# A change to a kernel

A Trainium2 kernel in raw Bass. Each change is traced through the code before it is run; then its result is given, and at the end why.

## The inputs

From the reference program:

~~~python
kernel_name = 'mk_adaln_attn_ffn_d2_seqx_r8_f7a60d'
~~~

The reference program's inputs, by name, type and shape:

~~~text
x: float32 [8, 256, 128]
condB_zX: float32 [8]
condB_zY: float32 [8]
condB_zR: float32 [8]
itok_B_0_7: int32 [8]
itok_B_0_2: int32 [8]
L0_attn_in_proj_w: float32 [4, 512, 128]
L0_attn_conv_w: float32 [4, 256, 4]
L0_attn_conv_b: float32 [4, 256]
L0_attn_x_proj_w: float32 [4, 40, 256]
L0_attn_dt_proj_w: float32 [4, 256, 8]
L0_attn_dt_proj_b: float32 [4, 256]
L0_attn_A_log: float32 [4, 256, 16]
L0_attn_D_skip: float32 [4, 256]
L0_attn_out_proj_w: float32 [4, 128, 256]
L0_attn_ln_g: float32 [128]
L0_attn_ln_b: float32 [128]
L0_cond2_W1: float32 [128, 512]
L0_cond2_b1: float32 [512]
L0_cond2_W2: float32 [512, 96]
L0_cond2_b2: float32 [96]
L0_cond2_We: float32 [8, 512, 32]
L0_cond2_be: float32 [8, 32]
L0_ffn_gate_kernel: float32 [128, 8]
L0_ffn_w0: float32 [8, 128, 512]
L0_ffn_w1: float32 [8, 128, 512]
L0_ffn_wo: float32 [8, 512, 128]
L1_cond_W1: float32 [128, 32]
L1_cond_b1: float32 [32]
L1_cond_v: float32 [32]
L1_attn_w_kv_down: float32 [128, 128]
L1_attn_w_kv_up: float32 [128, 2048]
L1_attn_w_q: float32 [128, 1024]
L1_attn_w_out: float32 [1024, 128]
L1_cond2_weight: float32 [8, 128, 128]
L1_cond2_bias: float32 [8, 128]
L1_ffn_w1: float32 [512, 128]
L1_ffn_w2: float32 [128, 512]
~~~

## The kernel

This version passes the check below. Parts that the changes do not touch are left out, as marked.

~~~python
from contextlib import ExitStack
import concourse.bass as bass
from concourse import mybir
F32 = mybir.dt.float32
BF16 = mybir.dt.bfloat16
I32 = mybir.dt.int32
U32 = mybir.dt.uint32
ALU = mybir.AluOpType
ACT = mybir.ActivationFunctionType
AX_X = mybir.AxisListType.X
P = 128
B, S, D = 8, 256, 128
TOK = B * S
NT = TOK // P
HALVES = 2
NS = 16
RANK = 8
TAPS = 4
LAYERS = 4
PAIR = 2 * S
NPAIR = B // 2
SLOTS = LAYERS * NPAIR
LN_EPS = 1e-5
BIG = 1.0e30
FF = 512
FC = FF // P
NE = 8
MC = 96
NH, HS = 16, 64
HD = NH * HS
SCALE = HS ** -0.5
TRI = 3 * P
ROUND = 1.5 * 2 ** 23
RT, RT_DIFF = 18, 12
XPN = 3 * 2 * NS + RANK
BC3 = 3 * 2 * NS
FC_TAP = 0
FC_Z = TAPS * 2 * P
FC_XP = FC_Z + 2 * P
FC_DTB = FC_XP + HALVES * XPN
FC_CB = FC_DTB + HALVES
FC_END = FC_CB + HALVES
SC_D = 0
SC_OUT = HALVES * P
SC_END = SC_OUT + HALVES * P
def wait(eng, sem, value):
    if isinstance(value, int) and value <= 0:
        return
    eng.wait_ge(sem, value)
def program(nc, io, stop_after=None):
    with ExitStack() as ctx:
        def sb(name, shape, dt=F32):
            return ctx.enter_context(nc.sbuf_tensor(name, shape, dt))
        def pb(name, shape, dt=F32):
            return ctx.enter_context(nc.psum_tensor(name, shape, dt))
        sems = {}
        def sem(name):
            if name not in sems:
                sems[name] = ctx.enter_context(nc.semaphore(name))
            return sems[name]
# ... lines 61 to 63 left out
        ps_Y = banks[:, 5, :].rearrange("p (a l) -> p a l", a=2)
        ps_F = [banks[:, 6 + i, :] for i in range(2)]
        ident = sb("ident", [P, P])
        mean_w = sb("mean_w", [P, P])
        ypad = sb("ypad", [P, B, S + 2])
        xs = sb("xs", [P, TOK])
        zb = sb("zb", [P, 3, B])
        lng = sb("lng", [P, 1])
# ... lines 72 to 77 left out
        wF = sb("wF", [P, FC_END])
        wS = sb("wS", [P, SC_END])
# ... lines 80 to 82 left out
        xm = [sb(f"xm{i}", [P, HALVES, PAIR]) for i in range(2)]
# ... lines 84 to 86 left out
        bc = [sb(f"bc{i}", [BC3, PAIR], BF16) for i in range(2)]
        xc = sb("xc", [P, PAIR])
        rstd = sb("rstd", [P, PAIR])
        xn = sb("xn", [P, 2, S + TAPS - 1])
        xh = sb("xh", [P, HALVES, PAIR])
# ... lines 92 to 99 left out
        dt8 = rstd[BC3:BC3 + RANK, :]
# ... lines 101 to 109 left out
        scrF = nc.dram_tensor("scrF", [LAYERS, P, FC_END], F32).ap()
        scrS = nc.dram_tensor("scrS", [LAYERS, P, SC_END], F32).ap()
        out_tok = io["out"].rearrange("b (c p) f -> p (b c) f", p=P)
        x_tok = io["x"].rearrange("b (c p) f -> p (b c) f", p=P)
        def layer_of(ap, L):
            return ap[bass.ds(L, 1)].rearrange("l p n -> (l p) n")
        a_h0, a_h1, a_h2, a_h3, a_dA0, a_dA1, a_Cb0, a_Cb1 = (
            t[:, :, :].rearrange("p a b -> p (a b)") for t in (*h, *dA, *Cb))
        def carve(area, *widths):
            at, got = 0, []
            for w in widths:
                got.append(area[:, at:at + w])
                at += w
            assert at <= area.shape[1], (at, area.shape)
            return got
        def fold(ap, a):
            return ap.rearrange("p (a b) -> p a b", a=a)
# ... lines 127 to 152 left out
        V = fold(V_, 2)
        qT, kT = (fold(t, 8) for t in carve(a_h2, 8 * S, 8 * S))
        Pr = carve(a_h3, *[TRI] * 4)
        PT = carve(a_dA0, *[TRI] * 4)
        sums, inv, negm = (t.rearrange("p (a b) -> p a b", a=2) for t in (ssum, sinv, smx))
# ... lines 158 to 178 left out
        def bank(k, n=512):
            return banks[:, k, 0:n]
        DONE_R = ("res", SLOTS + NPAIR)
        class Chain:
            def __init__(self, e, name, base=0):
                self.e, self.name, self.base, self.k = e, name, base, 0
            def __call__(self, ins):
                self.k += 1
                ins.then_inc(sem(self.name), 1)
            def sync(self):
                self.e.wait_ge(sem(self.name), self.base + self.k)
        def tail_sync(e):
            e.wait_ge(sem(DONE_R[0]), DONE_R[1])
            def dma(dst, src, name):
                e.dma_start(dst, src).then_inc(sem(name), 16)
# ... lines 194 to 211 left out
            def expert(x, k):
                a0, a1, ao = ex[k]
                dma(a0, layer_of(io["L0_ffn_w0"], x), f"ex{k}")
                dma(a1, layer_of(io["L0_ffn_w1"], x), f"ex{k}")
                dma(ao, io["L0_ffn_wo"][bass.ds(x, 1)].rearrange("a (c p) o -> p (a c) o", p=P), f"ex{k}")
# ... lines 217 to 238 left out
            def conditioned(b, q):
                sid = e.value_load(ids[0:1, bass.ds(b, 1)], min_val=0, max_val=NE - 1)
                e.wait_ge(sem("f_c"), b + 7)
                dma(fcw[q], layer_of(io["cw"], sid), f"cw{q}")
                dma(fcb[q], bass.AP(io["L1_cond2_bias"].tensor, sid * P, [[0, P], [1, P]]), f"cw{q}")
            def result(b, q):
                e.wait_ge(sem("f_o"), 2 * b + 6)
                dma(out_tok[:, bass.ds(b * 2, 2), :], fo[q], "out")
# ... lines 247 to 268 left out
        def tail_tensor(e):
# ... lines 270 to 283 left out
            def up(b, q):
                wait(e, sem("gelu"), 4 * b - 4)
                for c in range(FC):
                    m = e.matmul(fold(banks[:, 2 * q + c // 2, :], 2)[:, c % 2, :], mW1[:, c * P:(c + 1) * P],
                                 xs[:, bass.ds(b * S, S)], start=True, stop=True)
                m.then_inc(sem("up"), 1)
            def down(b, j, q):
                e.wait_ge(sem("gelu"), 4 * b + 4)
                e.wait_ge(sem(f"we{q}"), 32 * j + 32)
                e.wait_ge(sem("rT"), b + 7)
                for c in range(FC):
                    m = e.matmul(bank(4 + q, S), mWcat[q][:, c, :], mH[q][:, c, :], start=(c == 0), stop=(c == 3))
                m.then_inc(sem("dn"), 1)
# ... lines 297 to 312 left out
            def ex_up(G, g, k):
                for c in range(FC):
                    X = G * 4 + c
                    wait(e, sem("mo_int"), X - 1)
                    for w in range(2):
                        m = e.matmul(bank(2 * (c % 2) + w), ex[k][w][:, c * P:(c + 1) * P],
                                     rT[:, g * 512:(g + 1) * 512], start=True, stop=True)
                    m.then_inc(sem("mo_up"), 1)
            def ex_down(G, g, k):
                e.wait_ge(sem("mo_int"), 4 * G + 4)
                wait(e, sem("mo_acc"), 4 * G - 4)
                for j in range(4):
                    for c in range(FC):
                        m = e.matmul(bank(6 + g % 2)[:, j * P:(j + 1) * P], inter[g % 2][:, c, j * P:(j + 1) * P],
                                     ex[k][2][:, c, :], start=(c == 0), stop=(c == 3))
                m.then_inc(sem("mo_dn"), 1)
            def ex_body(j, first):
                for k in range(2):
                    e.wait_ge(sem(f"ex{k}"), 48 * j + 48)
                    for g in range(4):
                        G = j * 8 + k * 4 + g
                        ex_up(G, g, k)
                        if not (first and k == 0 and g == 0):
                            ex_down(G - 1, (g - 1) % 4, k if g else 1 - k)
# ... lines 337 to 376 left out
            def qk_bank(dst, w, rhs, c):
                for i in range(2):
                    m = e.matmul(fold(banks[:, dst, :], 2)[:, i, :], w[:, (c + i) * P:(c + i + 1) * P], rhs,
                                 start=True, stop=True)
                return m
            def scores(b, hp):
                wait(e, sem("P"), (16 * b + 2 * hp - 2) if hp >= 2 else 0)
# ... lines 384 to 393 left out
            def turn(b, hd):
                e.wait_ge(sem("P"), 16 * b + hd + 1)
                if hd >= 2:
                    e.wait_ge(sem("PT"), 16 * b + hd - 1)
                for k in range(3):
                    m = e.transpose(bank(4 + hd % 2)[:, k * P:(k + 1) * P], Pr[hd % 4][:, k * P:(k + 1) * P], ident[:])
                m.then_inc(sem("PT_ps"), 1)
            def values(b, hp):
                if hp == 4:
                    e.wait_ge(sem("att_y"), 4 * b + 2)
                for hd in (2 * hp, 2 * hp + 1):
                    e.wait_ge(sem("PT"), 16 * b + hd + 1)
                    c = (hd % 8) * HS
                    pt, v = PT[hd % 4], hd * HS
                    e.matmul(bank(6)[:, c:c + HS], pt[:, 0:P], V[:, 0, v:v + HS], start=True, stop=True)
                    e.matmul(bank(7)[:, c:c + HS], pt[:, P:2 * P], V[:, 0, v:v + HS], start=True, stop=False)
                    m = e.matmul(bank(7)[:, c:c + HS], pt[:, 2 * P:3 * P], V[:, 1, v:v + HS], start=False, stop=True)
                m.then_inc(sem("av"), 1)
# ... lines 412 to 493 left out
        def tail_scalar(e):
# ... lines 495 to 505 left out
            def gelu(b, q):
                e.wait_ge(sem("up"), b + 1)
                wait(e, sem("dn"), b - 1)
                for c in range(FC):
                    e.activation(mH[q][:, c, :], fold(banks[:, 2 * q + c // 2, :], 2)[:, c % 2, :], ACT.Gelu,
                                 bias=mB1[:, c:c + 1]).then_inc(sem("gelu"), 1)
# ... lines 512 to 519 left out
            def silu(G, first):
                for c in range(FC):
                    X = G * 4 + c
                    e.wait_ge(sem("mo_up"), X + 1)
                    if not (first and c < 2):
                        e.wait_ge(sem("mo_int"), X - 1)
                    e.activation(sil[c % 2], bank(2 * (c % 2)), ACT.Silu).then_inc(sem("mo_sil"), 1)
# ... lines 527 to 571 left out
                        m.then_inc(sem("P"), 1)
# ... lines 573 to 583 left out
        def tail_vector(e):
# ... lines 585 to 608 left out
            def each(ap):
                return ap.unsqueeze(2).to_broadcast([P, NT, NE])
            iota = io_.unsqueeze(1).to_broadcast([P, NT, NE])
            def top(m, oh):
                r(e.tensor_reduce(m, lg, AX_X, ALU.max)); r.sync()
                r(e.tensor_tensor(tmp, lg, each(m), ALU.is_equal)); r.sync()
                r(e.scalar_tensor_tensor(out=tmp, in0=tmp, scalar=-100.0, in1=iota, op0=ALU.mult, op1=ALU.add)); r.sync()
                r(e.tensor_reduce(i1, tmp, AX_X, ALU.min)); r.sync()
                r(e.tensor_tensor(oh, tmp, each(i1), ALU.is_equal)); r.sync()
# ... lines 618 to 633 left out
            def ex_mul(G, g):
                for c in range(FC):
                    e.wait_ge(sem("mo_sil"), G * 4 + c + 1)
                    e.tensor_tensor(inter[g % 2][:, c, :], sil[c % 2], bank(2 * (c % 2) + 1), ALU.mult
                                    ).then_inc(sem("mo_int"), 1)
            def ex_acc(G, g, x):
                e.wait_ge(sem("mo_dn"), G + 1)
                for j in range(4):
                    t = 4 * g + j
                    e.scalar_tensor_tensor(out=xt[:, t, :], in0=bank(6 + g % 2)[:, j * P:(j + 1) * P],
                                           scalar=oh1[:, t, bass.ds(x, 1)], in1=xt[:, t, :], op0=ALU.mult, op1=ALU.add
                                           ).then_inc(sem("mo_acc"), 1)
            def ex_body(j, first):
                for k in range(2):
                    for g in range(4):
                        G = j * 8 + k * 4 + g
                        ex_mul(G, g)
                        if not (first and k == 0 and g == 0):
                            ex_acc(G - 1, (g - 1) % 4, j * 2 + k - (0 if g else 1))
# ... lines 653 to 703 left out
                def maxima(hp):
                    e.wait_ge(sem("S2_ps"), 8 * b + hp + 1)
                    lo = 2 * (hp % 2)
                    for jc in range(2):
                        c0, n = (0, P) if jc == 0 else (P, 2 * P)
                        m = e.tensor_reduce(smx2[:, jc, 2 * hp:2 * hp + 2], banks[:, lo:lo + 2, c0:c0 + n], AX_X, ALU.max)
                        m.then_inc(sem("smax"), 1)
                    e.wait_ge(sem("smax"), 16 * b + 2 * hp + 2)
                    e.tensor_scalar(negm[:, :, 2 * hp:2 * hp + 2], smx2[:, :, 2 * hp:2 * hp + 2], -SCALE, None, ALU.mult
                                    ).then_inc(sem("negm"), 1)
                def turned(hd):
                    e.wait_ge(sem("PT_ps"), 16 * b + hd + 1)
                    if hd >= 4:
                        e.wait_ge(sem("av"), 8 * b + hd // 2 - 1)
                    e.tensor_copy(PT[hd % 4], bank(4 + hd % 2, TRI)).then_inc(sem("PT"), 1)
                def finish(half):
                    e.wait_ge(sem("av"), 8 * b + 4 * half + 4)
                    hs = slice(8 * half, 8 * half + 8)
                    e.reciprocal(inv[:, :, hs], sums[:, :, hs]).then_inc(sem("inv"), 1)
                    e.wait_ge(sem("inv"), 2 * b + half + 1)
                    for jc in range(2):
                        e.tensor_tensor(y[:, jc, half * 512:(half + 1) * 512].rearrange("p (h d) -> p h d", h=8),
                                        bank(6 + jc).rearrange("p (h d) -> p h d", h=8),
                                        inv[:, jc, hs].unsqueeze(2).to_broadcast([P, 8, HS]), ALU.mult
                                        ).then_inc(sem("att_y"), 1)
# ... lines 729 to 759 left out
            def quantise(m, src, tmp_t, dst, row):
                m(e.tensor_reduce(fr[:, 2, :], src, AX_X, ALU.max, apply_absolute_value=True)); m.sync()
                m(e.tensor_scalar(fr[:, 2, :], fr[:, 2, :], LN_EPS, None, ALU.max)); m.sync()
                m(e.reciprocal(fr[:, 3, :], fr[:, 2, :]))
                m(e.tensor_scalar(fr[:, row, :], fr[:, 2, :], fsm[:, 14 + (row != 1):15 + (row != 1)], None, ALU.mult)); m.sync()
                m(e.tensor_scalar(fr[:, 3, :], fr[:, 3, :], 127.0, None, ALU.mult)); m.sync()
                for t in range(2):
                    m(e.tensor_scalar(tmp_t[:, t, :], src[:, t, :], fr[:, 3, t:t + 1], ROUND, ALU.mult, ALU.add))
                m.sync()
                m(e.tensor_scalar(tmp_t, tmp_t, -ROUND, 127.0, ALU.add, ALU.min)); m.sync()
                e.tensor_scalar(dst, tmp_t, -128.0, None, ALU.max).then_inc(sem("f_q" if row == 1 else "f_q2"), 1)
# ... lines 771 to 793 left out
        def _(e):
# ... lines 795 to 800 left out
            def prepare(L):
                e.wait_ge(sem("scr"), 32 * L + 32)
                e.dma_start(raw_in, layer_of(io["in_w"], L)).then_inc(sem("raw"), 16)
                e.dma_start(raw_cw, bass.AP(io["conv_w"].tensor, L * (TAPS * 2 * P), [[0, P], [1, TAPS * 2 * P]])
                            ).then_inc(sem("raw"), 16)
                e.dma_start(bunF[:, FC_Z:FC_CB], layer_of(io["zxp_w"], L)).then_inc(sem("raw"), 16)
                e.dma_start(raw_out, layer_of(io["out_w"], L)).then_inc(sem("raw"), 16)
                e.dma_start(raw_sm, layer_of(io["small"], L)).then_inc(sem("raw"), 16)
                e.wait_ge(sem("bun"), 5 * L + 5)
                e.dma_start(layer_of(scrF, L), bunF).then_inc(sem("scr"), 16)
                e.dma_start(layer_of(scrS, L), bunS).then_inc(sem("scr"), 16)
            def load(L):
                wait(e, sem("dt"), L * (2 * NPAIR))
                wait(e, sem("dt_ps"), L * (2 * NPAIR))
                e.dma_start(wF[:], layer_of(scrF, L)).then_inc(sem("wF"), 16)
                e.dma_start(wdt[BC3:BC3 + RANK, :], layer_of(io["dt_w"], L)).then_inc(sem("wF"), 16)
                wait(e, sem("o_ps"), L * NPAIR)
                e.dma_start(wS[:], layer_of(scrS, L)).then_inc(sem("wS"), 16)
            e.sem_inc(sem("scr"), 32)
            with e.Fori(0, LAYERS) as L:
# ... lines 821 to 827 left out
        def _(e):
            count = [0]
            def const(ins):
                count[0] += 1
                ins.then_inc(sem("const"), 1)
                e.wait_ge(sem("const"), count[0])
            def diagonal(t, value, base, cols):
                const(e.affine_select(out=t, in_=t, compare_op=ALU.not_equal, fill=value, base=base,
                                      pattern=cols, channel_multiplier=1))
# ... lines 837 to 842 left out
            diagonal(tri[:, 0:1], 2.0, -1, [[0, 1]])
            diagonal(tri[:, P - 1:P], 2.0, 2 - P, [[0, 1]])
            const(e.memset(mean_w[:], 1.0 / P))
            const(e.memset(eps[:], LN_EPS))
            const(e.memset(xn[:, :, 0:TAPS - 1], 0.0))
            for part in range(3):
                if part == 0:
# ... lines 850 to 854 left out
            def slot(p, q):
                for i in range(2):
                    n = 2 * p + i
                    for half in range(HALVES):
                        hb = h[2 * i + half]
                        e.wait_ge(sem("scan"), 2 * n + half + 1)
                        e.wait_ge(sem("C"), 8 * n + 8)
                        e.tensor_tensor(hb[:], hb[:], Cb[i][:], ALU.mult).then_inc(sem("hC"), 1)
            with e.Fori(0, SLOTS) as p:
                slot(p, 0)
            tail_gpsimd(e)
        def cols(t):
            c = (t % NPAIR) * PAIR
            return bass.ds(c, PAIR)
        def pe_mean(e, t, q):
            e.wait_ge(sem("res"), t + 1)
            wait(e, sem("dt"), 2 * t)
            e.matmul(ps_F[0][:], mean_w[:], xs[:, cols(t)], start=True, stop=True).then_inc(sem("mean"), 1)
        def dve_center(e, t, q):
            e.wait_ge(sem("mean"), t + 1)
            e.tensor_tensor(xc[:], xs[:, cols(t)], ps_F[0][:], ALU.subtract).then_inc(sem("xc"), 1)
        def act_square(e, t, q):
            e.wait_ge(sem("xc"), t + 1)
            e.activation(rstd[:], xc[:], ACT.Square).then_inc(sem("sq"), 1)
        def pe_var(e, t, q):
            e.wait_ge(sem("sq"), t + 1)
            e.matmul(ps_F[1][:], mean_w[:], rstd[:], start=True, stop=True).then_inc(sem("var"), 1)
        def act_rstd(e, t, q):
            e.wait_ge(sem("var"), t + 1)
            e.activation(rstd[:], ps_F[1][:], ACT.Ln, bias=eps[:, 0:1]).then_inc(sem("lnv"), 1)
            e.wait_ge(sem("lnv"), t + 1)
            e.activation(rstd[:], rstd[:], ACT.Exp, scale=-0.5).then_inc(sem("rstd"), 1)
        def dve_norm(e, t, q):
            e.wait_ge(sem("rstd"), t + 1)
            e.scalar_tensor_tensor(out=xc[:], in0=xc[:], scalar=lng[:, 0:1], in1=rstd[:],
                                   op0=ALU.mult, op1=ALU.mult).then_inc(sem("xg"), 1)
            e.wait_ge(sem("xg"), t + 1)
            e.tensor_scalar(xn[:, :, TAPS - 1:], xc[:].rearrange("p (b l) -> p b l", b=2), lnb[:, 0:1], None,
                            ALU.add).then_inc(sem("xn"), 1)
        def pe_conv(e, t, q):
            e.wait_ge(sem("xn"), t + 1)
            e.wait_ge(sem("wF"), 32 * (t // NPAIR) + 32)
            for half in range(HALVES):
                for k in range(TAPS):
                    m = e.matmul(ps_F[half][:].rearrange("p (b l) -> p b l", b=2),
                                 wF[:, FC_TAP + k * 2 * P + half * P:FC_TAP + k * 2 * P + (half + 1) * P],
                                 xn[:, :, k:k + S], start=(k == 0), stop=(k == TAPS - 1))
                m.then_inc(sem("conv"), 1)
        def dve_xh(e, t, q):
            for half in range(HALVES):
                e.wait_ge(sem("conv"), 2 * t + half + 1)
                e.tensor_scalar(xh[:, half, :], ps_F[half][:], wF[:, FC_CB + half:FC_CB + half + 1], None,
                                ALU.add).then_inc(sem("xh"), 1)
        def act_th(e, t, q):
            e.wait_ge(sem("xh"), 2 * t + 2)
            e.activation(th[:], xh[:], ACT.Tanh).then_inc(sem("th"), 1)
        def dve_xm(e, t, q):
            e.wait_ge(sem("th"), t + 1)
            e.scalar_tensor_tensor(out=xm[q][:], in0=th[:], scalar=1.0, in1=xh[:],
                                   op0=ALU.add, op1=ALU.mult).then_inc(sem("xm"), 1)
        def pe_z(e, t, q):
            for half in range(HALVES):
                e.wait_ge(sem("xh"), 2 * t + half + 1)
                c = FC_Z + half * P
                e.matmul(ps_F[half][:].rearrange("p (b l) -> p b l", b=2), wF[:, c:c + P],
                         xn[:, :, TAPS - 1:], start=True, stop=True).then_inc(sem("z_ps"), 1)
        def act_zt(e, t, q):
            e.wait_ge(sem("xm"), t + 1)
            for half in range(HALVES):
                e.wait_ge(sem("z_ps"), 2 * t + half + 1)
                e.activation(th[:, half, :], ps_F[half][:], ACT.Tanh, scale=0.5).then_inc(sem("zt"), 1)
        def dve_zs(e, t, q):
            for half in range(HALVES):
                e.wait_ge(sem("zt"), 2 * t + half + 1)
                e.scalar_tensor_tensor(out=zs[q][:, half, :], in0=th[:, half, :], scalar=1.0,
                                       in1=ps_F[half][:], op0=ALU.add, op1=ALU.mult).then_inc(sem("zs"), 1)
        def pe_xproj(e, t, q):
            e.wait_ge(sem("zs"), 2 * t + 1)
            e.wait_ge(sem("xm"), t + 1)
            for half in range(HALVES):
                c = FC_XP + half * XPN
                m = e.matmul(ps_F[0][0:XPN, :], wF[:, c:c + XPN], xm[q][:, half, :],
                             start=(half == 0), stop=(half == 1))
            m.then_inc(sem("xd"), 1)
        def dve_split(e, t, q):
            e.wait_ge(sem("xd"), t + 1)
            m = 2 * NS
            e.tensor_copy(bc[q][:, :], ps_F[0][0:BC3, :]).then_inc(sem("split"), 1)
            e.tensor_copy(dt8, ps_F[0][BC3:XPN, :]).then_inc(sem("split"), 1)
            e.wait_ge(sem("split"), 5 * t + 1)
            e.tensor_tensor(r1, ps_F[0][0:BC3, :], bc[q][:, :], ALU.subtract).then_inc(sem("split"), 1)
            e.wait_ge(sem("split"), 5 * t + 3)
            e.tensor_copy(r2[2 * m:BC3, :], r1[2 * m:BC3, :]).then_inc(sem("split"), 1)
            e.tensor_copy(bc[q][m:2 * m, :], r1[m:2 * m, :]).then_inc(sem("split"), 1)
            e.wait_ge(sem("split"), 5 * t + 4)
            e.tensor_tensor(bc[q][2 * m:BC3, :], r1[2 * m:BC3, :], r2[2 * m:BC3, :],
                            ALU.subtract).then_inc(sem("bc"), 1)
        def pe_dt(e, t, q):
            for half in range(HALVES):
                if half == 0:
                    e.wait_ge(sem("split"), 5 * t + 2)
                    e.wait_ge(sem("zs"), 2 * t + 2)
                    e.wait_ge(sem("res"), t - 1 + NPAIR)
                else:
                    e.wait_ge(sem("bc"), t + 1)
                e.matmul(ps_F[1 - half][:], wdt[BC3:BC3 + RANK, half * P:(half + 1) * P], dt8,
                         start=True, stop=True).then_inc(sem("dt_ps"), 1)
        def dve_amin(e, t, q):
            for half in range(HALVES):
                e.wait_ge(sem("dt_ps"), 2 * t + half + 1)
                e.tensor_scalar(xh[:, half, :], ps_F[1 - half][:], wF[:, FC_DTB + half:FC_DTB + half + 1], 40.0,
                                ALU.add, ALU.min).then_inc(sem("amin"), 1)
        def act_softplus(e, t, q):
            e.wait_ge(sem("amin"), 2 * t + 2)
            e.activation(xh[:], xh[:], ACT.Exp).then_inc(sem("sp"), 1)
            e.wait_ge(sem("sp"), 2 * t + 1)
            e.activation(xh[:], xh[:], ACT.Ln, bias=1.0).then_inc(sem("sp"), 1)
        def dve_dt(e, t, q):
            e.wait_ge(sem("sp"), 2 * t + 2)
            for half in range(HALVES):
                e.scalar_tensor_tensor(out=dt[:, half, :], in0=ps_F[1 - half][:],
                                       scalar=wF[:, FC_DTB + half:FC_DTB + half + 1], in1=xh[:, half, :],
                                       op0=ALU.add, op1=ALU.max).then_inc(sem("dt"), 1)
            e.wait_ge(sem("dt"), 2 * t + 2)
            e.tensor_tensor(u[:], dt[:], xm[q][:], ALU.mult).then_inc(sem("u"), 1)
        def pe_B(e, p, q, i):
            n = 2 * p + i
            if i == 0:
                e.wait_ge(sem("bc"), p + 1)
            for g in range(4):
                wait(e, sem("mul"), 8 * n + 2 * g - 2)
                for j in range(4):
                    m = e.matmul(ps_B[g % 2][:, j, :], sel[:, 4 * g + j, :], bc[q][:, i * S:(i + 1) * S],
                                 start=True, stop=True)
                m.then_inc(sem("B"), 1)
        def pe_C(e, p, q, i, lo, hi):
            n = 2 * p + i
            for c in range(lo, hi):
                wait(e, sem("C"), 8 * n + c)
                for j in range(2):
                    m = e.matmul(ps_C[:, j, :], sel[:, NS + 2 * c + j, :], bc[q][:, i * S:(i + 1) * S],
                                 start=True, stop=True)
                m.then_inc(sem("C_ps"), 1)
        def act_C(e, p, q, i, lo, hi):
            n = 2 * p + i
            wait(e, sem("hC"), 2 * n - 2)
            for c in range(lo, hi):
                e.wait_ge(sem("C_ps"), 8 * n + c + 1)
                e.activation(Cb[i][:, 2 * c:2 * c + 2, :], ps_C, ACT.Copy).then_inc(sem("C"), 1)
        def act_dA(e, p, q, i, half):
            n = 2 * p + i
            if i == 0 and half == 0:
                wait(e, sem("dA"), 4 * p)
                e.activation(A_cur[q][:], A_all[:, bass.ds(p // NPAIR, 1), :].rearrange("p l s -> p (l s)"),
                             ACT.Copy).then_inc(sem("A_cur"), 1)
                e.wait_ge(sem("A_cur"), p + 1)
                e.wait_ge(sem("dt"), 2 * p + 2)
            wait(e, sem("scan"), 2 * n + half - 1)
            if isinstance(p, int) and p == 0:
                e.wait_ge(sem("dA0"), 2)
            for s in range(NS):
                m = e.activation(dA[half][:, s, 1:S], dt[:, half, i * S + 1:(i + 1) * S], ACT.Exp,
                                 scale=A_cur[q][:, half * NS + s:half * NS + s + 1])
            m.then_inc(sem("dA"), 1)
        def dve_mul(e, p, q, i, g):
            n = 2 * p + i
            e.wait_ge(sem("B"), 4 * n + g + 1)
            if g == 0:
                e.wait_ge(sem("u"), p + 1)
                if isinstance(p, int) and p == 0:
                    e.wait_ge(sem("scr"), 32 * LAYERS + 32)
            for half in range(HALVES):
                e.tensor_tensor(h[2 * i + half][:, 4 * g:4 * g + 4, :], ps_B[g % 2],
                                u[:, half, i * S:(i + 1) * S].unsqueeze(1).to_broadcast([P, 4, S]),
                                ALU.mult).then_inc(sem("mul"), 1)
        def dve_scan(e, p, q, i, half):
            n = 2 * p + i
            e.wait_ge(sem("dA"), 2 * n + half + 1)
            e.wait_ge(sem("mul"), 8 * n + 8)
            hb = h[2 * i + half][:, :, :].rearrange("p s l -> p (s l)")
            e.tensor_tensor_scan(hb, dA[half][:, :, :].rearrange("p s l -> p (s l)"), hb, 0.0,
                                 ALU.mult, ALU.add).then_inc(sem("scan"), 1)
        def pe_sum(e, p, q, i, half):
            n = 2 * p + i
            e.wait_ge(sem("hC"), 2 * n + half + 1)
            if half == 0:
                wait(e, sem("gate"), n)
            if i == 0 and half == 0:
                e.wait_ge(sem("wS"), 16 * (p // NPAIR) + 16)
            for s in range(NS):
                e.matmul(ps_Y[:, half, :], ident[:], h[2 * i + half][:, s, :], start=(s == 0), stop=False)
            e.matmul(ps_Y[:, half, :], wS[:, SC_D + half * P:SC_D + (half + 1) * P],
                     xm[q][:, half, i * S:(i + 1) * S], start=False, stop=True).then_inc(sem("y"), 1)
        def dve_gate(e, p, q, i):
            n = 2 * p + i
            e.wait_ge(sem("y"), 2 * n + 2)
            e.tensor_tensor(yz[:, :, i, :], ps_Y, zs[q][:, :, i * S:(i + 1) * S],
                            ALU.mult).then_inc(sem("gate"), 1)
        def pe_out(e, p, q):
            e.wait_ge(sem("gate"), 2 * p + 2)
            if isinstance(p, int) and p >= SLOTS - 2:
                e.wait_ge(sem("dt"), 2 * SLOTS)
                wait(e, sem("res"), p + NPAIR)
            else:
                e.wait_ge(sem("zs"), 2 * p + 6)
            for half in range(HALVES):
                m = e.matmul(ps_F[1][:], wS[:, SC_OUT + half * P:SC_OUT + (half + 1) * P],
                             yz[:, half, :, :].rearrange("p i l -> p (i l)"), start=(half == 0), stop=(half == 1))
            m.then_inc(sem("o_ps"), 1)
        def dve_res(e, p, q):
            e.wait_ge(sem("o_ps"), p + 1)
            e.tensor_tensor(xs[:, cols(p)], xs[:, cols(p)], ps_F[1][:], ALU.add).then_inc(sem("res"), 1)
            e.wait_ge(sem("res"), p + 1 + NPAIR)
        def pe_slot(e, p, q, prev, nxt):
            r = 1 - q
            for i in range(2):
                if nxt and i == 0:
                    pe_mean(e, p + 1, r)
                pe_B(e, p, q, i)
                if i == 0:
                    if nxt:
                        pe_var(e, p + 1, r)
                    pe_C(e, p, q, i, 0, 8)
                    if nxt:
                        pe_conv(e, p + 1, r)
                    if prev:
                        pe_sum(e, p - 1, r, 1, 0)
                    if nxt:
                        pe_z(e, p + 1, r)
                    if prev:
                        pe_sum(e, p - 1, r, 1, 1)
                else:
                    if prev:
                        pe_out(e, p - 1, r)
                    if nxt:
                        pe_xproj(e, p + 1, r)
                    pe_C(e, p, q, i, 0, 8)
                    if nxt:
                        pe_dt(e, p + 1, r)
                    pe_sum(e, p, q, 0, 0)
                    pe_sum(e, p, q, 0, 1)
        def act_slot(e, p, q, prev, nxt):
            r = 1 - q
            for i in range(2):
                if nxt and i == 1:
                    act_zt(e, p + 1, r)
                act_dA(e, p, q, i, 0)
                if nxt and i == 0:
                    act_square(e, p + 1, r)
                act_C(e, p, q, i, 0, 4)
                if nxt and i == 0:
                    act_rstd(e, p + 1, r)
                act_dA(e, p, q, i, 1)
                act_C(e, p, q, i, 4, 8)
                if nxt and i == 0:
                    act_th(e, p + 1, r)
                if nxt and i == 1:
                    act_softplus(e, p + 1, r)
        def dve_slot(e, p, q, prev, nxt):
            r = 1 - q
            for i in range(2):
                dve_mul(e, p, q, i, 0)
                if nxt:
                    (dve_center, dve_zs)[i](e, p + 1, r)
                dve_mul(e, p, q, i, 1)
                dve_mul(e, p, q, i, 2)
                if i == 1 and nxt:
                    dve_split(e, p + 1, r)
                dve_mul(e, p, q, i, 3)
                if i == 0 and nxt:
                    dve_norm(e, p + 1, r)
                if i == 1 and prev:
                    dve_res(e, p - 1, r)
                dve_scan(e, p, q, i, 0)
                if nxt:
                    (dve_xh, dve_amin)[i](e, p + 1, r)
                dve_scan(e, p, q, i, 1)
                if i == 0:
                    if prev:
                        dve_gate(e, p - 1, r, 1)
                    if nxt:
                        dve_xm(e, p + 1, r)
                else:
                    dve_gate(e, p, q, 0)
                    if nxt:
                        dve_dt(e, p + 1, r)
        def slots(e, slot):
            slot(e, 0, 0, False, True)
            with e.Fori(0, (SLOTS - 2) // 2) as j:
                slot(e, j * 2 + 1, 1, True, True)
                slot(e, j * 2 + 2, 0, True, True)
            slot(e, SLOTS - 1, 1, True, False)
        LAST, LQ = SLOTS - 1, 1
        @block.tensor
        def _(e):
            e.wait_ge(sem("x_in"), 16)
            e.wait_ge(sem("const"), CONSTS)
            for k in range(4):
                wait(e, sem("xT"), k - 1)
                for j in range(4):
                    m = e.transpose(ps_F[k % 2][:, j * P:(j + 1) * P], xtok[:, 4 * k + j, :], ident[:])
                m.then_inc(sem("xT_ps"), 1)
            for k in range(4):
                e.wait_ge(sem("xT"), 4 if k < 2 else 4)
                wait(e, sem("lapx"), k - 1)
                e.matmul(ps_F[k % 2][:].rearrange("p (b l) -> p b l", b=2), tri,
                         ypad[:, 2 * k:2 * k + 2, 1:S + 1], start=True, stop=True).then_inc(sem("lapx_ps"), 1)
            pe_mean(e, 0, 0)
            pe_var(e, 0, 0)
            pe_conv(e, 0, 0)
            pe_z(e, 0, 0)
            pe_xproj(e, 0, 0)
            pe_dt(e, 0, 0)
            slots(e, pe_slot)
            pe_sum(e, LAST, LQ, 1, 0)
            pe_sum(e, LAST, LQ, 1, 1)
            pe_out(e, LAST, LQ)
            tail_tensor(e)
        @block.scalar
        def _(e):
            for k in range(4):
                e.wait_ge(sem("xT_ps"), k + 1)
                e.activation(ypad[:, 2 * k:2 * k + 2, 1:S + 1], ps_F[k % 2][:].rearrange("p (b l) -> p b l", b=2),
                             ACT.Copy).then_inc(sem("xT"), 1)
            for k in range(4):
                e.wait_ge(sem("lapx_ps"), k + 1)
                e.activation(lapx[:, 2 * k:2 * k + 2, :], ps_F[k % 2][:].rearrange("p (b l) -> p b l", b=2),
                             ACT.Copy).then_inc(sem("lapx"), 1)
            e.wait_ge(sem("alog_in"), 16)
            e.activation(A_all[:], A_all[:], ACT.Exp).then_inc(sem("A"), 1)
            e.wait_ge(sem("A"), 1)
            e.activation(A_all[:], A_all[:], ACT.Copy, scale=-1.0).then_inc(sem("A"), 1)
            e.wait_ge(sem("A"), 2)
            act_square(e, 0, 0)
            act_rstd(e, 0, 0)
            act_th(e, 0, 0)
            act_zt(e, 0, 0)
            act_softplus(e, 0, 0)
            slots(e, act_slot)
            tail_scalar(e)
        @block.vector
        def _(e):
            y = ypad[:, :, 1:S + 1]
            count = [0]
            def du(ins):
                count[0] += 1
                ins.then_inc(sem("du"), 1)
                e.wait_ge(sem("du"), count[0])
            def per_batch(j):
                return zb[:, j, :].unsqueeze(2).to_broadcast([P, B, S])
# ... lines 1205 to 1219 left out
            e.sem_inc(sem("res"), NPAIR)
            e.wait_ge(sem("const"), CONSTS)
            with e.Fori(0, LAYERS) as L:
                e.wait_ge(sem("raw"), 80 * L + 80)
# ... lines 1224 to 1229 left out
                for half in range(HALVES):
                    e.tensor_scalar(bunS[:, SC_D + half * P:SC_D + (half + 1) * P], ident[:],
                                    raw_sm[:, HALVES + half:HALVES + half + 1], None, ALU.mult
                                    ).then_inc(sem("bun"), 1)
                e.tensor_scalar(bunS[:, SC_OUT:SC_END], raw_out, 0.5, None, ALU.mult).then_inc(sem("bun"), 1)
            e.wait_ge(sem("ln_in"), 32)
            dve_center(e, 0, 0)
            dve_norm(e, 0, 0)
            dve_xh(e, 0, 0)
            dve_xm(e, 0, 0)
            dve_zs(e, 0, 0)
            dve_split(e, 0, 0)
# ... lines 1242 to 1244 left out
            dve_gate(e, LAST, LQ, 1)
            dve_res(e, LAST, LQ)
            tail_vector(e)
CONSTS = 15
def laid_out(a):
    import numpy as np
    def halves_first(w):
        n = w.shape[2]
        return w.reshape(LAYERS, HALVES, P, n).transpose(0, 2, 1, 3).reshape(LAYERS, P, HALVES * n)
    in_t = a["L0_attn_in_proj_w"].transpose(0, 2, 1)
    xp = a["L0_attn_x_proj_w"].transpose(0, 2, 1)
    xp = np.concatenate([xp[:, :, RANK:]] * 3 + [xp[:, :, :RANK]], axis=2)
    col = lambda n: a[n].reshape(LAYERS, HALVES, P).transpose(0, 2, 1)
    return {
        "in_w": in_t[:, :, :2 * P],
        "conv_w": a["L0_attn_conv_w"].transpose(0, 2, 1),
        "zxp_w": np.concatenate([in_t[:, :, 2 * P:], halves_first(xp), col("L0_attn_dt_proj_b")], axis=2),
        "out_w": halves_first(a["L0_attn_out_proj_w"].transpose(0, 2, 1)),
        "small": np.concatenate([col("L0_attn_conv_b"), col("L0_attn_D_skip")], axis=2),
        "dt_w": a["L0_attn_dt_proj_w"].transpose(0, 2, 1),
        "b1c": a["L0_cond2_b1"].reshape(FC, P).T,
        "cw": a["L1_cond2_weight"].transpose(0, 2, 1),
        "f1t": a["L1_ffn_w1"].T,
        "f2t": a["L1_ffn_w2"].T.reshape(FC, P, P).transpose(1, 0, 2).reshape(P, FF),
        "A_log": a["L0_attn_A_log"].reshape(LAYERS, HALVES, P, NS).transpose(2, 0, 1, 3).reshape(P, -1),
    }
def constants():
    import numpy as np
    j, l = np.arange(S)[:, None], np.arange(S)[None, :]
    keep = np.stack([l <= j, l >= j, l != j])
    by_part = keep.reshape(3, 2, P, S).transpose(2, 0, 1, 3)
    return {
        "iota8": (100 + np.arange(NE)).astype(np.float32),
        "pmask": np.where(by_part, 0, -BIG).astype(np.float32).reshape(P, -1),
        "pcnt": by_part.sum(-1).astype(np.float32).reshape(P, -1),
        "cmask": np.where(np.arange(P)[None, :] <= np.arange(P)[:, None], 0, -BIG).astype(np.float32),
    }
SAME = ["x", "condB_zX", "condB_zY", "condB_zR", "itok_B_0_7", "itok_B_0_2", "L0_attn_ln_g", "L0_attn_ln_b",
# ... lines 1283 to 1285 left out
def kernel(**inputs):
# ... lines 1287 to 1292 left out
    io = {n: nc.dram_tensor(f"in_{n}", v.shape, mybir.dt.from_np(v.dtype), kind="ExternalInput").ap()
          for n, v in arrays.items()}
    io["out"] = nc.dram_tensor("out_x", (B, S, D), F32, kind="ExternalOutput").ap()
# ... lines 1296 to 1299 left out
~~~

## The check

Each version is built for the chip and then run in the instruction-level simulator with its race detector on. The run must end, and the outputs must be finite and agree with the reference within bounds. A version can fail by a data race, a semaphore race, a deadlock, NaN or inf, wrong values, a read of memory that it has not written, or a refusal by the build. The simulator fills memory that was never written with NaN and refuses most reads of bytes that still belong to an earlier tile.

## Change 1, to the kernel above

~~~diff
--- before.py
+++ after.py
@@ -65,6 +65,7 @@
         ps_F = [banks[:, 6 + i, :] for i in range(2)]
         ident = sb("ident", [P, P])
         mean_w = sb("mean_w", [P, P])
+        center_w = sb("center_w", [P, P])
         ypad = sb("ypad", [P, B, S + 2])
         xs = sb("xs", [P, TOK])
         zb = sb("zb", [P, 3, B])
@@ -843,6 +844,7 @@
             diagonal(tri[:, 0:1], 2.0, -1, [[0, 1]])
             diagonal(tri[:, P - 1:P], 2.0, 2 - P, [[0, 1]])
             const(e.memset(mean_w[:], 1.0 / P))
+            const(e.tensor_tensor(center_w[:], ident[:], mean_w[:], ALU.subtract))
             const(e.memset(eps[:], LN_EPS))
             const(e.memset(xn[:, :, 0:TAPS - 1], 0.0))
             for part in range(3):
@@ -866,16 +868,13 @@
         def cols(t):
             c = (t % NPAIR) * PAIR
             return bass.ds(c, PAIR)
-        def pe_mean(e, t, q):
+        def pe_center(e, t, q):
             e.wait_ge(sem("res"), t + 1)
             wait(e, sem("dt"), 2 * t)
-            e.matmul(ps_F[0][:], mean_w[:], xs[:, cols(t)], start=True, stop=True).then_inc(sem("mean"), 1)
-        def dve_center(e, t, q):
-            e.wait_ge(sem("mean"), t + 1)
-            e.tensor_tensor(xc[:], xs[:, cols(t)], ps_F[0][:], ALU.subtract).then_inc(sem("xc"), 1)
+            e.matmul(ps_F[0][:], center_w[:], xs[:, cols(t)], start=True, stop=True).then_inc(sem("cen"), 1)
         def act_square(e, t, q):
-            e.wait_ge(sem("xc"), t + 1)
-            e.activation(rstd[:], xc[:], ACT.Square).then_inc(sem("sq"), 1)
+            e.wait_ge(sem("cen"), t + 1)
+            e.activation(rstd[:], ps_F[0][:], ACT.Square).then_inc(sem("sq"), 1)
         def pe_var(e, t, q):
             e.wait_ge(sem("sq"), t + 1)
             e.matmul(ps_F[1][:], mean_w[:], rstd[:], start=True, stop=True).then_inc(sem("var"), 1)
@@ -886,7 +885,7 @@
             e.activation(rstd[:], rstd[:], ACT.Exp, scale=-0.5).then_inc(sem("rstd"), 1)
         def dve_norm(e, t, q):
             e.wait_ge(sem("rstd"), t + 1)
-            e.scalar_tensor_tensor(out=xc[:], in0=xc[:], scalar=lng[:, 0:1], in1=rstd[:],
+            e.scalar_tensor_tensor(out=xc[:], in0=ps_F[0][:], scalar=lng[:, 0:1], in1=rstd[:],
                                    op0=ALU.mult, op1=ALU.mult).then_inc(sem("xg"), 1)
             e.wait_ge(sem("xg"), t + 1)
             e.tensor_scalar(xn[:, :, TAPS - 1:], xc[:].rearrange("p (b l) -> p b l", b=2), lnb[:, 0:1], None,
@@ -900,12 +899,11 @@
                                  wF[:, FC_TAP + k * 2 * P + half * P:FC_TAP + k * 2 * P + (half + 1) * P],
                                  xn[:, :, k:k + S], start=(k == 0), stop=(k == TAPS - 1))
                 m.then_inc(sem("conv"), 1)
-        def dve_xh(e, t, q):
+        def act_th(e, t, q):
             for half in range(HALVES):
                 e.wait_ge(sem("conv"), 2 * t + half + 1)
-                e.tensor_scalar(xh[:, half, :], ps_F[half][:], wF[:, FC_CB + half:FC_CB + half + 1], None,
-                                ALU.add).then_inc(sem("xh"), 1)
-        def act_th(e, t, q):
+                e.activation(xh[:, half, :], ps_F[half][:], ACT.Identity, bias=wF[:, FC_CB + half:FC_CB + half + 1]
+                             ).then_inc(sem("xh"), 1)
             e.wait_ge(sem("xh"), 2 * t + 2)
             e.activation(th[:], xh[:], ACT.Tanh).then_inc(sem("th"), 1)
         def dve_xm(e, t, q):
@@ -936,23 +934,24 @@
                 m = e.matmul(ps_F[0][0:XPN, :], wF[:, c:c + XPN], xm[q][:, half, :],
                              start=(half == 0), stop=(half == 1))
             m.then_inc(sem("xd"), 1)
+        def act_round(e, t, q):
+            e.wait_ge(sem("xd"), t + 1)
+            e.activation(bc[q][:, :], ps_F[0][0:BC3, :], ACT.Copy).then_inc(sem("hi"), 1)
+            e.activation(dt8, ps_F[0][BC3:XPN, :], ACT.Copy).then_inc(sem("hi"), 1)
         def dve_split(e, t, q):
-            e.wait_ge(sem("xd"), t + 1)
+            e.wait_ge(sem("hi"), 2 * t + 1)
             m = 2 * NS
-            e.tensor_copy(bc[q][:, :], ps_F[0][0:BC3, :]).then_inc(sem("split"), 1)
-            e.tensor_copy(dt8, ps_F[0][BC3:XPN, :]).then_inc(sem("split"), 1)
-            e.wait_ge(sem("split"), 5 * t + 1)
             e.tensor_tensor(r1, ps_F[0][0:BC3, :], bc[q][:, :], ALU.subtract).then_inc(sem("split"), 1)
-            e.wait_ge(sem("split"), 5 * t + 3)
+            e.wait_ge(sem("split"), 3 * t + 1)
             e.tensor_copy(r2[2 * m:BC3, :], r1[2 * m:BC3, :]).then_inc(sem("split"), 1)
             e.tensor_copy(bc[q][m:2 * m, :], r1[m:2 * m, :]).then_inc(sem("split"), 1)
-            e.wait_ge(sem("split"), 5 * t + 4)
+            e.wait_ge(sem("split"), 3 * t + 2)
             e.tensor_tensor(bc[q][2 * m:BC3, :], r1[2 * m:BC3, :], r2[2 * m:BC3, :],
                             ALU.subtract).then_inc(sem("bc"), 1)
         def pe_dt(e, t, q):
             for half in range(HALVES):
                 if half == 0:
-                    e.wait_ge(sem("split"), 5 * t + 2)
+                    e.wait_ge(sem("hi"), 2 * t + 2)
                     e.wait_ge(sem("zs"), 2 * t + 2)
                     e.wait_ge(sem("res"), t - 1 + NPAIR)
                 else:
@@ -977,11 +976,11 @@
                                        op0=ALU.add, op1=ALU.max).then_inc(sem("dt"), 1)
             e.wait_ge(sem("dt"), 2 * t + 2)
             e.tensor_tensor(u[:], dt[:], xm[q][:], ALU.mult).then_inc(sem("u"), 1)
-        def pe_B(e, p, q, i):
+        def pe_B(e, p, q, i, lo, hi):
             n = 2 * p + i
-            if i == 0:
+            if i == 0 and lo == 0:
                 e.wait_ge(sem("bc"), p + 1)
-            for g in range(4):
+            for g in range(lo, hi):
                 wait(e, sem("mul"), 8 * n + 2 * g - 2)
                 for j in range(4):
                     m = e.matmul(ps_B[g % 2][:, j, :], sel[:, 4 * g + j, :], bc[q][:, i * S:(i + 1) * S],
@@ -1034,17 +1033,19 @@
             hb = h[2 * i + half][:, :, :].rearrange("p s l -> p (s l)")
             e.tensor_tensor_scan(hb, dA[half][:, :, :].rearrange("p s l -> p (s l)"), hb, 0.0,
                                  ALU.mult, ALU.add).then_inc(sem("scan"), 1)
-        def pe_sum(e, p, q, i, half):
+        def pe_sum(e, p, q, i, half, part):
             n = 2 * p + i
-            e.wait_ge(sem("hC"), 2 * n + half + 1)
-            if half == 0:
-                wait(e, sem("gate"), n)
-            if i == 0 and half == 0:
-                e.wait_ge(sem("wS"), 16 * (p // NPAIR) + 16)
-            for s in range(NS):
+            if part == 0:
+                e.wait_ge(sem("hC"), 2 * n + half + 1)
+                if half == 0:
+                    wait(e, sem("gate"), n)
+            for s in range(4 * part, 4 * part + 4):
                 e.matmul(ps_Y[:, half, :], ident[:], h[2 * i + half][:, s, :], start=(s == 0), stop=False)
-            e.matmul(ps_Y[:, half, :], wS[:, SC_D + half * P:SC_D + (half + 1) * P],
-                     xm[q][:, half, i * S:(i + 1) * S], start=False, stop=True).then_inc(sem("y"), 1)
+            if part == 3:
+                if i == 0 and half == 0:
+                    e.wait_ge(sem("wS"), 16 * (p // NPAIR) + 16)
+                e.matmul(ps_Y[:, half, :], wS[:, SC_D + half * P:SC_D + (half + 1) * P],
+                         xm[q][:, half, i * S:(i + 1) * S], start=False, stop=True).then_inc(sem("y"), 1)
         def dve_gate(e, p, q, i):
             n = 2 * p + i
             e.wait_ge(sem("y"), 2 * n + 2)
@@ -1067,77 +1068,99 @@
             e.wait_ge(sem("res"), p + 1 + NPAIR)
         def pe_slot(e, p, q, prev, nxt):
             r = 1 - q
-            for i in range(2):
-                if nxt and i == 0:
-                    pe_mean(e, p + 1, r)
-                pe_B(e, p, q, i)
-                if i == 0:
-                    if nxt:
-                        pe_var(e, p + 1, r)
-                    pe_C(e, p, q, i, 0, 8)
-                    if nxt:
-                        pe_conv(e, p + 1, r)
-                    if prev:
-                        pe_sum(e, p - 1, r, 1, 0)
-                    if nxt:
-                        pe_z(e, p + 1, r)
-                    if prev:
-                        pe_sum(e, p - 1, r, 1, 1)
-                else:
-                    if prev:
-                        pe_out(e, p - 1, r)
-                    if nxt:
-                        pe_xproj(e, p + 1, r)
-                    pe_C(e, p, q, i, 0, 8)
-                    if nxt:
-                        pe_dt(e, p + 1, r)
-                    pe_sum(e, p, q, 0, 0)
-                    pe_sum(e, p, q, 0, 1)
+            def sums(i, half, part):
+                if i == 1:
+                    pe_sum(e, p, q, 0, half, part)
+                elif prev:
+                    pe_sum(e, p - 1, r, 1, half, part)
+            def front(f):
+                if nxt:
+                    f(e, p + 1, r)
+            pe_C(e, p, q, 0, 0, 1)
+            front(pe_center)
+            sums(0, 0, 0)
+            pe_C(e, p, q, 0, 1, 2)
+            sums(0, 0, 1)
+            pe_B(e, p, q, 0, 2, 3)
+            pe_C(e, p, q, 0, 2, 3)
+            front(pe_var)
+            sums(0, 0, 2)
+            pe_B(e, p, q, 0, 3, 4)
+            pe_C(e, p, q, 0, 3, 4)
+            sums(0, 0, 3)
+            for part in range(4):
+                pe_C(e, p, q, 0, 4 + part, 5 + part)
+                sums(0, 1, part)
+            pe_B(e, p, q, 1, 0, 2)
+            front(pe_conv)
+            pe_C(e, p, q, 1, 0, 1)
+            sums(1, 0, 0)
+            pe_C(e, p, q, 1, 1, 2)
+            front(pe_z)
+            sums(1, 0, 1)
+            pe_B(e, p, q, 1, 2, 3)
+            pe_C(e, p, q, 1, 2, 3)
+            sums(1, 0, 2)
+            pe_B(e, p, q, 1, 3, 4)
+            if prev:
+                pe_out(e, p - 1, r)
+            front(pe_xproj)
+            pe_C(e, p, q, 1, 3, 4)
+            sums(1, 0, 3)
+            pe_C(e, p, q, 1, 4, 5)
+            sums(1, 1, 0)
+            front(pe_dt)
+            for part in range(1, 4):
+                pe_C(e, p, q, 1, 4 + part, 5 + part)
+                sums(1, 1, part)
+            if nxt:
+                pe_B(e, p + 1, r, 0, 0, 2)
         def act_slot(e, p, q, prev, nxt):
             r = 1 - q
-            for i in range(2):
-                if nxt and i == 1:
-                    act_zt(e, p + 1, r)
-                act_dA(e, p, q, i, 0)
-                if nxt and i == 0:
-                    act_square(e, p + 1, r)
-                act_C(e, p, q, i, 0, 4)
-                if nxt and i == 0:
-                    act_rstd(e, p + 1, r)
-                act_dA(e, p, q, i, 1)
-                act_C(e, p, q, i, 4, 8)
-                if nxt and i == 0:
-                    act_th(e, p + 1, r)
-                if nxt and i == 1:
-                    act_softplus(e, p + 1, r)
+            def front(f):
+                if nxt:
+                    f(e, p + 1, r)
+            act_dA(e, p, q, 0, 0)
+            act_C(e, p, q, 0, 0, 2)
+            front(act_square)
+            act_C(e, p, q, 0, 2, 8)
+            act_dA(e, p, q, 0, 1)
+            front(act_rstd)
+            act_dA(e, p, q, 1, 0)
+            front(act_th)
+            act_C(e, p, q, 1, 0, 2)
+            front(act_zt)
+            act_C(e, p, q, 1, 2, 4)
+            front(act_round)
+            act_C(e, p, q, 1, 4, 8)
+            act_dA(e, p, q, 1, 1)
+            front(act_softplus)
         def dve_slot(e, p, q, prev, nxt):
             r = 1 - q
-            for i in range(2):
-                dve_mul(e, p, q, i, 0)
+            def front(f):
                 if nxt:
-                    (dve_center, dve_zs)[i](e, p + 1, r)
-                dve_mul(e, p, q, i, 1)
-                dve_mul(e, p, q, i, 2)
-                if i == 1 and nxt:
-                    dve_split(e, p + 1, r)
-                dve_mul(e, p, q, i, 3)
-                if i == 0 and nxt:
-                    dve_norm(e, p + 1, r)
-                if i == 1 and prev:
-                    dve_res(e, p - 1, r)
-                dve_scan(e, p, q, i, 0)
-                if nxt:
-                    (dve_xh, dve_amin)[i](e, p + 1, r)
-                dve_scan(e, p, q, i, 1)
-                if i == 0:
-                    if prev:
-                        dve_gate(e, p - 1, r, 1)
-                    if nxt:
-                        dve_xm(e, p + 1, r)
-                else:
-                    dve_gate(e, p, q, 0)
-                    if nxt:
-                        dve_dt(e, p + 1, r)
+                    f(e, p + 1, r)
+            for g in range(4):
+                dve_mul(e, p, q, 0, g)
+            dve_scan(e, p, q, 0, 0)
+            if prev:
+                dve_gate(e, p - 1, r, 1)
+            dve_scan(e, p, q, 0, 1)
+            front(dve_norm)
+            dve_mul(e, p, q, 1, 0)
+            dve_mul(e, p, q, 1, 1)
+            front(dve_xm)
+            dve_mul(e, p, q, 1, 2)
+            front(dve_zs)
+            dve_mul(e, p, q, 1, 3)
+            front(dve_split)
+            if prev:
+                dve_res(e, p - 1, r)
+            dve_scan(e, p, q, 1, 0)
+            front(dve_amin)
+            dve_scan(e, p, q, 1, 1)
+            dve_gate(e, p, q, 0)
+            front(dve_dt)
         def slots(e, slot):
             slot(e, 0, 0, False, True)
             with e.Fori(0, (SLOTS - 2) // 2) as j:
@@ -1159,15 +1182,17 @@
                 wait(e, sem("lapx"), k - 1)
                 e.matmul(ps_F[k % 2][:].rearrange("p (b l) -> p b l", b=2), tri,
                          ypad[:, 2 * k:2 * k + 2, 1:S + 1], start=True, stop=True).then_inc(sem("lapx_ps"), 1)
-            pe_mean(e, 0, 0)
+            pe_center(e, 0, 0)
             pe_var(e, 0, 0)
             pe_conv(e, 0, 0)
             pe_z(e, 0, 0)
             pe_xproj(e, 0, 0)
             pe_dt(e, 0, 0)
+            pe_B(e, 0, 0, 0, 0, 2)
             slots(e, pe_slot)
-            pe_sum(e, LAST, LQ, 1, 0)
-            pe_sum(e, LAST, LQ, 1, 1)
+            for half in range(HALVES):
+                for part in range(4):
+                    pe_sum(e, LAST, LQ, 1, half, part)
             pe_out(e, LAST, LQ)
             tail_tensor(e)
         @block.scalar
@@ -1189,6 +1214,7 @@
             act_rstd(e, 0, 0)
             act_th(e, 0, 0)
             act_zt(e, 0, 0)
+            act_round(e, 0, 0)
             act_softplus(e, 0, 0)
             slots(e, act_slot)
             tail_scalar(e)
@@ -1233,9 +1259,7 @@
                                     ).then_inc(sem("bun"), 1)
                 e.tensor_scalar(bunS[:, SC_OUT:SC_END], raw_out, 0.5, None, ALU.mult).then_inc(sem("bun"), 1)
             e.wait_ge(sem("ln_in"), 32)
-            dve_center(e, 0, 0)
             dve_norm(e, 0, 0)
-            dve_xh(e, 0, 0)
             dve_xm(e, 0, 0)
             dve_zs(e, 0, 0)
             dve_split(e, 0, 0)
@@ -1245,7 +1269,7 @@
             dve_gate(e, LAST, LQ, 1)
             dve_res(e, LAST, LQ)
             tail_vector(e)
-CONSTS = 15
+CONSTS = 16
 def laid_out(a):
     import numpy as np
     def halves_first(w):
~~~

### Trace

1. The diff in order.
   - New SBUF `center_w` [128,128] fp32, 512 B per partition, plus one `const` on GpSimd; `CONSTS` goes from 15 to 16.
   - `pe_mean`/`dve_center` become `pe_center` (sem `cen`). `act_square` and `dve_norm` read `ps_F[0]` (bank 6).
   - `dve_xh` moves to ScalarE inside `act_th`, as Identity with a bias from `wF`.
   - `act_round` (sem `hi`) takes two copies from `dve_split`, so `split` drops from 5 to 3 per t. `pe_dt` waits on `hi`.
   - `pe_B` gets `lo, hi`; `pe_sum` gets four parts, with the `wS` wait in part 3.
   - All three slot orders are new. `pe_B(p+1, 0..2)` moves to the end of slot p, with a prelude call for p=0. The preludes and final sums follow suit.

2. Is `center_w` written from ready data and covered? Each `const` waits for its own count, so `mean_w` is complete. The `ident` fill is in omitted lines. One added `const` gives 16, and TensorE waits for `CONSTS`. GpSimd reads only SBUF. (I - 1/128) applied to x is exactly x minus its mean, and the matrix is symmetric. Two semaphore names go (`mean`, `xc`) and two come (`cen`, `hi`). The SBUF total cannot be formed; growth is 512 B.

3. Does bank 6 keep the centred value until `dve_norm`? `pe_center(t)` waits `dt` 2t, which is `dve_dt(t-1)`'s last read. The next bank 6 writer is `pe_conv(t)`, which waits `xn` t+1, after `dve_norm`. `pe_out(p-1)` and `pe_var` write bank 7 only. `dve_norm` has one PSUM input and one SBUF input, which is legal. ScalarE's square finishes before `var`, hence before VectorE's read of the bank.

4. The prelude loses an order: `act_square(0)` used to follow `dve_center`, issued after the bundling loop. Now `cen` needs only `res` >= 1, and VectorE gives `sem_inc(res, 4)` before that loop, so `rstd` and banks 6 and 7 are touched during bundling. Printed bundling touches `bunS`, `raw_out`, `raw_sm`, `ident`; none is `rstd` by name. The carving of `bunS` and `raw_*` is left out, so an alias cannot be excluded, but none is shown. `xs` is read by TensorE after the same `res` wait as before.

5. `xh` and `th`: ScalarE writes `xh` for t after `conv`, which follows `xn`, `cen` and `dt` 2t, so `dve_dt(t-1)` has read `xh`. `pe_z` waits `xh` 2t+half+1, now ScalarE's evacuation. `th` is rewritten after `dve_zs(t-1)`, under that same `dt`. `act_zt` waits `xm`. `wF` is read by ScalarE after `conv`, so after the load; the next load waits `dt` 8L, downstream of it. Identity's bias is a [128,1] fp32 operand, which the engine accepts.

6. Split counts per t: r1 gives 3t+1, r2 3t+2, the middle copy 3t+3. The waits 3t+1 and 3t+2 match them. The final `bc` increment follows the middle copy on VectorE's strict FIFO. ScalarE's first copy is `hi` 2t+1, waited before r1. `bc[r]`'s old readers, `pe_B` and `pe_C` of slot p-1, precede `pe_xproj(p+1)` on TensorE, whose matmuls complete in program order, and `xd` gates the copy.

7. Can the second ScalarE copy collide with r1 in bank 6? After `hi` 2t+1 VectorE reads partitions 0-95 while ScalarE reads 96-103. The Trainium skill's PSUM page says two engines on one bank collide per 32-partition quadrant, and different quadrants ran clean. Quadrants 0-2 against 3 are disjoint. `pe_dt` half 1 writes bank 6 after `bc` t+1, and half 0 already waited `hi` 2t+2. Both readers are covered.

8. Are the accumulation groups in `ps_Y` still sound? Both halves share bank 5. Calls run half 0 parts 0..3, then half 1 parts 0..3, so half 1's start comes after half 0 stops. Matmuls slipped between parts write other banks: 6/7 by `ps_F`, and `ps_B`/`ps_C`, whose lines are omitted. `gate` n guards half 0's start.

9. Is `wS` in place? Slot p=4: `pe_out(3)` is issued before `sums(1,0,3)`, whose wait is 32. The load waits `o_ps` 4, from that very `pe_out`. No cycle, and the ident matmuls in parts 0-2 do not read `wS`.

10. Overwrites from new orders.
   - `dve_mul(p,0)` writes `h[0]`,`h[1]`. Its first `B` comes from the tail of slot p-1, after `sums(1,1,3)`.
   - `dve_mul(p,1)` writes `h[2]`,`h[3]`; `B` for i=1 comes after `sums(0,1,3)`.
   - `dve_xm(p+1)` writes `xm[r]`, last read in `sums(0,1,3)`, before `pe_conv`.
   - `dve_zs(p+1)` writes `zs[r]` after `dve_gate(p-1,1)`.
   - `dve_gate(p,0)` writes `yz` after `y` 2n+2, after `pe_out(p-1)`.
   - `dt` is rewritten after `sp`, behind `act_dA(p,1,1)`.
   - Early `pe_B` waits `mul` 8n'-2, the g=2 reads of the previous n, then 8n' for g=1. `pe_C` for i=0 needs no `bc` wait, since this `pe_B` waited `bc` p+2 already.

11. Deadlock, middle slot p, n=2p. TensorE: C(0,0), center (res p+2, given by res(p-3)), sum part 0 (`hC` 2n-1, from the previous slot's scans). `pe_var` needs the square, which follows C 0 and 1, both issued earlier. ScalarE's `dA(0,1)` needs scan 2n, already done. `act_rstd` precedes `dA(1,0)`, and `dve_norm` follows scan(0,1): consistent. `pe_conv` then feeds `act_th`; C(1,1) needs ScalarE's C(1,0), after `act_th`. `sums(1,0,0)` needs `gate` n, issued after scan(0,0), and `hC` 2n+1.
   `pe_z` follows `xh`; `xm` precedes mul(1,2); B(1,3) precedes `pe_out`, which needs `zs` 2p+4, produced before mul(1,3). `act_zt` needs no later C. ScalarE's C(1,3) awaits `pe_C` after `pe_xproj`, which needs only `zs` and `xm`. `act_round` gives `hi`; split and res(p-1) yield `res` p+4, exactly what `pe_dt(p+1)` asks. C 5..7, `dA(1,1)`, scan(1,1), `gate(p,0)` and softplus then follow. No ring.

12. Ends. p=0: `pe_dt(0)` asks res 3 and `pe_dt(1)` asks 4, both met by the initial 4; `act_round(0)` precedes softplus. p=14: `pe_out(13)` asks `zs` 32, from t=15. p=15: `pe_out(14)` asks dt 32 and res 18; `pe_out(15)` asks res 19, given by res(14). The last `pe_sum` asks gate 31, which `gate(15,0)` supplies.

13. No printed line yields a fault. The riskiest new access is the shared bank 6 read in step 7, closed by the disjoint quadrants and by `hi` 2t+2 before `pe_dt`. The remaining risk is hidden aliasing of `rstd` in the earlier prelude (step 4), or a hidden tail dependence. The forecast is a pass.

Verdict before the run: it passes the check (chance of passing: 83 in 100).

### Result

The version passed the check.

## Why change 1 passed

A near version deadlocked:

~~~text
DeadlockException: Deadlock detected!
simulate(): machine quiescent with 10 timeline(s) still parked — deadlock:
  Core 0: PE waits for SP, SP waits for PE.
  The program has branches, so an instruction said to be still to come may never run.
  Core 0: PE is stuck at I-1315 (Matmult, kernel.py:1047): wS (Sem111) is 16 and must be >= 32. SP I-138 (DMACopy, kernel.py:819) would add 16, but comes 1 instruction after I-5587, where SP is stuck.
[cut]
~~~

From that version to this one:

~~~diff
--- before.py
+++ after.py
@@ -1103,9 +1103,9 @@
             sums(1, 0, 2)
             pe_B(e, p, q, 1, 3, 4)
+            if prev:
+                pe_out(e, p - 1, r)
             front(pe_xproj)
             pe_C(e, p, q, 1, 3, 4)
             sums(1, 0, 3)
-            if prev:
-                pe_out(e, p - 1, r)
             pe_C(e, p, q, 1, 4, 5)
             sums(1, 1, 0)
~~~

The new order could most easily have broken at the weight reload for the second layer. In slot 4, `sums(1, 0, 3)` runs `pe_sum` part 3, whose line `e.wait_ge(sem("wS"), 16 * (p // NPAIR) + 16)` asks 32. The copy that supplies the second 16 sits in `load` behind `wait(e, sem("o_ps"), L * NPAIR)`, which for `L` = 1 asks 4. The fourth `o_ps` comes from `pe_out(3)`, which is issued in slot 4 as `pe_out(e, p - 1, r)`.

In this version that call stands after `pe_B(e, p, q, 1, 3, 4)`, ahead of `sums(1, 0, 3)`, so TensorE issues the increment before it waits. Its own waits, `gate` 8 and `zs` 12, are met by `gate(3,1)` and `dve_zs` of t = 5, and neither needs the `sums(1, 0, 3)` of slot 4.

The near version put the call after `sums(1, 0, 3)`. Its message shows the resulting ring: PE stuck at the Matmult I-1315 with `wS` 16 where 32 is needed, and SP I-138, which would add 16, one instruction behind I-5587, where SP is stuck. That I-5587 is the `o_ps` wait is read from the code; the message does not name its semaphore. The deciding rule is in the code: an in-order queue cannot pass a wait whose increment depends on its own later instruction.

The trace in hindsight. The forecast was right. Step 9 decided it: `wS` 32 in slot 4, `o_ps` 4 from `pe_out(3)`, and the call issued first. The near run confirms that ring when the call moves below. Step 13 nevertheless named the bank 6 read as riskiest; both places have a closing line. The pass settles for the simulator the deadlock walk of step 11 and the end counts of step 12. Step 4 (whether bundling areas alias `rstd`), the `ident` fill in step 2 and the `ps_B`/`ps_C` banks in step 8 rested on left-out lines; the checker reported no race there. The chip was not run. The quadrant argument of step 7 rests on the Trainium skill's PSUM page.

To carry over. When an engine's issue order is rearranged around a reloaded weight buffer, take the first slot of the second layer and check that the increment which releases the reload is issued before the wait for the reloaded buffer on the same queue.
